# A change to a kernel

A Trainium2 kernel in Tile for eight cores. Each change is traced through the code before it is run; then its result is given, and at the end why.

## The inputs

From the reference program:

~~~python
kernel_name = 'mk_conv_seq_d2_conv_nchw256_57440d'
~~~

The reference program's inputs, by name, type and shape, before any split over the cores:

~~~text
x: bfloat16 [4, 256, 64, 64]
L0_conv_q_weight: bfloat16 [32, 256]
L0_conv_k_weight: bfloat16 [32, 256]
L0_conv_v_weight: bfloat16 [256, 256]
L0_conv_gamma: bfloat16 [1]
L1_conv_wf: bfloat16 [32, 256]
L1_conv_bf: bfloat16 [32]
L1_conv_wg: bfloat16 [32, 256]
L1_conv_bg: bfloat16 [32]
L1_conv_wh: bfloat16 [32, 256]
L1_conv_bh: bfloat16 [32]
L1_conv_wv: bfloat16 [256, 32]
L1_conv_bv: bfloat16 [256]
L1_conv_gamma: bfloat16 [1]
~~~

## The kernel

This version passes the check below.

~~~python
import concourse.bass as bass
import concourse.tile as tile
from concourse import mybir
from concourse.masks import make_identity
from concourse.libnrt import (
    PhysicalAddress,
    get_dma_mask_from_physical,
    logical_to_physical_core_id,
)
F32 = mybir.dt.float32
BF16 = mybir.dt.bfloat16
F16 = mybir.dt.float16
AF = mybir.ActivationFunctionType
OP = mybir.AluOpType
AX = mybir.AxisListType
ET = mybir.EngineType
HALF = 2048
QC = 256
NCH = HALF // QC
MS = 4096.0
PIECE = 512
def input_shard_spec():
    return {"x": (("core_a", "core_b"), None, None, None)}
def kernel(tc, ins, outs):
    nc = tc.nc
    out = outs[0].rearrange("b (t p) h w -> p b t (h w)", p=128)
    x = ins["x"].rearrange("b (t p) h w -> p (b t) (h w)", p=128)
    import contextlib
    with contextlib.ExitStack() as es:
        const = es.enter_context(tc.sbuf_pool(name="const", bufs=1))
        work = es.enter_context(tc.sbuf_pool(name="work", bufs=2))
        ppool = es.enter_context(tc.sbuf_pool(name="pp", bufs=4))
        ps_s = es.enter_context(tc.psum_pool(name="ps_s", bufs=2))
        ps_b = es.enter_context(tc.psum_pool(name="ps_b", bufs=1))
        scratch = {"tags": [0, 1, 2, 3], "n": 0}
        def bank(shape, dt, name, tag=None):
            if tag is None:
                tag = scratch["tags"][scratch["n"] % len(scratch["tags"])]
                scratch["n"] += 1
            return ps_b.tile(shape, dt, name=name, tag=f"b{tag}")
        pid = nc.sync.partition_id()
        half = pid % 2
        identb = const.tile([128, 128], BF16, name="identb")
        identh = const.tile([128, 128], F16, name="identh")
        make_identity(nc, identb[:])
        make_identity(nc, identh[:])
        xsb = const.tile([128, 2, 2 * HALF], BF16, name="xsb")
        qk_nat = const.tile([64, 256], BF16, name="qk_nat")
        fgh_nat = const.tile([96, 256], BF16, name="fgh_nat")
        wv_nat = const.tile([128, 2, 256], BF16, name="wv_nat")
        wv1_nat = const.tile([128, 2, 32], BF16, name="wv1_nat")
        nc.scalar.dma_start(out=qk_nat[0:32], in_=ins["L0_conv_q_weight"][:, :])
        nc.scalar.dma_start(out=qk_nat[32:64], in_=ins["L0_conv_k_weight"][:, :])
        nc.scalar.dma_start(
            out=wv_nat[:],
            in_=ins["L0_conv_v_weight"][:, :].rearrange("(t p) c -> p t c", p=128),
        )
        for j in range(2):
            for h, off in ((0, half * HALF), (1, (1 - half) * HALF)):
                nc.sync.dma_start(
                    out=xsb[:, :, h * HALF + j * 1024 : h * HALF + (j + 1) * 1024],
                    in_=x[:, :, bass.ds(off + j * 1024, 1024)],
                )
        for i, w in enumerate(["wf", "wg", "wh"]):
            nc.sync.dma_start(
                out=fgh_nat[32 * i : 32 * i + 32], in_=ins["L1_conv_" + w][:, :]
            )
        nc.sync.dma_start(
            out=wv1_nat[:],
            in_=ins["L1_conv_wv"][:, :].rearrange("(t p) c -> p t c", p=128),
        )
        gam0 = const.tile([128, 1], BF16, name="gam0")
        gam1 = const.tile([128, 1], BF16, name="gam1")
        nc.sync.dma_start(
            out=gam0[:], in_=ins["L0_conv_gamma"][:].unsqueeze(0).to_broadcast([128, 1])
        )
        nc.sync.dma_start(
            out=gam1[:], in_=ins["L1_conv_gamma"][:].unsqueeze(0).to_broadcast([128, 1])
        )
        bcol = const.tile([128, 4], BF16, name="bcol")
        nc.gpsimd.memset(bcol[:], 0.0)
        nc.sync.dma_start(out=bcol[0:32, 0:1], in_=ins["L1_conv_bf"][:].unsqueeze(1))
        nc.sync.dma_start(out=bcol[64:96, 0:1], in_=ins["L1_conv_bf"][:].unsqueeze(1))
        nc.sync.dma_start(out=bcol[0:32, 1:2], in_=ins["L1_conv_bg"][:].unsqueeze(1))
        nc.sync.dma_start(out=bcol[0:32, 2:3], in_=ins["L1_conv_bh"][:].unsqueeze(1))
        bv_row = const.tile([1, 256], BF16, name="bv_row")
        nc.sync.dma_start(out=bv_row[:], in_=ins["L1_conv_bv"][:].unsqueeze(0))
        gam = const.tile([128, 2], F32, name="gam")
        bias = const.tile([128, 2], F32, name="bias")
        kbias = const.tile([128, 1], F32, name="kbias")
        nc.vector.memset(kbias[:], 0.0)
        nc.vector.memset(kbias[32:33, :], MS)
        nc.vector.memset(kbias[96:97, :], MS)
        bh = const.tile([32, 1], BF16, name="bh")
        def small_vectors():
            nc.vector.tensor_copy(gam[:, 0:1], gam0[:])
            nc.vector.tensor_copy(gam[:, 1:2], gam1[:])
            nc.vector.tensor_copy(bias[:], bcol[:, 0:2])
            nc.vector.memset(bias[32:33, 1:2], MS)
            nc.vector.tensor_copy(bh[:], bcol[0:32, 2:3])
        flag_i = const.tile([1, 1], mybir.dt.int32, name="flag_i")
        ident1 = const.tile([128, 128], F32, name="ident1")
        nc.gpsimd.tensor_copy(ident1[:], identb[:])
        ones = const.tile([128, 1], BF16, name="ones")
        nc.vector.memset(ones[:], 1.0)
        wq = const.tile([128, 2, 128], BF16, name="wq")
        wk = const.tile([128, 2, 192], BF16, name="wk")
        wf = const.tile([128, 2, 128], BF16, name="wf")
        wg = const.tile([128, 2, 128], BF16, name="wg")
        wh = const.tile([128, 2, 32], BF16, name="wh")
        wvT = const.tile([128, 2, 256], BF16, name="wvT")
        wv1 = const.tile([33, 256], F16, name="wv1")
        wv1b = const.tile([32, 256], BF16, name="wv1b")
        qa = const.tile([128, HALF], F16, name="qa")
        ka = const.tile([128, HALF], F16, name="ka")
        sq = const.tile([128, 2, HALF], BF16, name="sq")
        va = const.tile([128, 32, 258], F16, name="va")
        fa = const.tile([128, HALF], F16, name="fa")
        ga = const.tile([128, HALF], F16, name="ga")
        ha = const.tile([128, 32, 34], F16, name="ha")
        y16 = const.tile([128, 2, HALF], F16, name="y16")
        mxall = const.tile([128, 16, 16], F32, name="mxall")
        mx0 = const.tile([128, 16, 16], F32, name="mx0")
        mcol = const.tile([128, NCH, 2, 2], F16, name="mcol")
        gbuf = const.tile([128, 4, 8, 2, PIECE], BF16, name="gbuf")
        for t in (wq, wk, wf, wg):
            nc.vector.memset(t[:], 0.0)
        nc.gpsimd.memset(va[:, :, 256:257], 1.0)
        nc.gpsimd.memset(ga[64:128, :], 0.0)
        nc.gpsimd.memset(ga[96:97, :], MS)
        nc.gpsimd.memset(ha[:, :, 32:34], 1.0)
        def clamp_copy(eng, dst, src):
            eng(dst, src)
        def wt_qk():
            pt = bank([128, 2, 64], BF16, "pt")
            for c in range(2):
                nc.tensor.transpose(
                    pt[:, c, :], qk_nat[:, c * 128 : c * 128 + 128], identb[0:64, 0:64]
                )
            nc.vector.tensor_copy(wq[:, :, 0:32], pt[:, :, 0:32])
            nc.vector.tensor_copy(wq[:, :, 64:96], pt[:, :, 0:32])
            nc.vector.tensor_copy(wk[:, :, 64:96], pt[:, :, 32:64])
        def wt_v():
            pt = bank([128, 2, 256], BF16, "pt")
            for c in range(2):
                for o in range(2):
                    nc.tensor.transpose(
                        pt[:, c, o * 128 : o * 128 + 128],
                        wv_nat[:, o, c * 128 : c * 128 + 128],
                        identb[:],
                    )
            nc.scalar.copy(wvT[:], pt[:])
        def wt_l1():
            pt = bank([128, 2, 96], BF16, "pt")
            for c in range(2):
                nc.tensor.transpose(
                    pt[:, c, :], fgh_nat[:, c * 128 : c * 128 + 128], identb[0:96, 0:96]
                )
            nc.vector.tensor_copy(wf[:, :, 0:32], pt[:, :, 0:32])
            nc.vector.tensor_copy(wf[:, :, 64:96], pt[:, :, 0:32])
            nc.vector.tensor_copy(wg[:, :, 0:32], pt[:, :, 32:64])
            nc.vector.tensor_copy(wh[:], pt[:, :, 64:96])
            pt = bank([32, 256], BF16, "pt")
            for c in range(2):
                nc.tensor.transpose(pt[:, c * 128 : c * 128 + 128], wv1_nat[:, c, :], identb[:])
            nc.vector.tensor_copy(wv1[0:32, :], pt[:])
            nc.vector.tensor_copy(wv1b[:], pt[:])
            pb = bank([1, 256], F32, "pb")
            nc.tensor.matmul(pb[:], bh[:], wv1b[:], start=True, stop=True)
            nc.vector.tensor_tensor(wv1[32:33, :], pb[:], bv_row[:], OP.add)
        def proj_q(j):
            js = slice(j * 512, j * 512 + 512)
            pq = ps_s.tile([128, 512], F32, name="pq", tag="s")
            for c in range(2):
                nc.tensor.matmul(pq[:], wq[:, c, :], xsb[:, c, js], start=(c == 0), stop=(c == 1))
            nc.vector.tensor_copy(qa[:, js], pq[:])
            nc.vector.tensor_tensor(sq[:, 0, js], qa[:, js], qa[:, js], OP.mult)
        def proj_k(j):
            js = slice(j * 512, j * 512 + 512)
            pk = ps_s.tile([128, 512], F32, name="pk", tag="s")
            for h in range(2):
                for c in range(2):
                    nc.tensor.matmul(
                        pk[:],
                        wk[:, c, 64:192] if h == 0 else wk[:, c, 0:128],
                        xsb[:, c, h * HALF + j * 512 : h * HALF + j * 512 + 512],
                        start=(h == 0 and c == 0), stop=(h == 1 and c == 1),
                    )
            nc.scalar.activation(ka[:, js], pk[:], AF.Identity, bias=kbias[:])
            nc.vector.tensor_tensor(sq[:, 1, js], ka[:, js], ka[:, js], OP.mult)
        vorder = [t for j in range(16) for t in (j, 16 + j)]
        def proj_v(i):
            pv = bank([128, 2, 256], F32, "pv")
            t0, t1 = vorder[2 * i], vorder[2 * i + 1]
            for k, t in enumerate((t0, t1)):
                for c in range(2):
                    nc.tensor.matmul(
                        pv[:, k, :], xsb[:, c, t * 128 : t * 128 + 128], wvT[:, c, :],
                        start=(c == 0), stop=(c == 1),
                    )
            eng = nc.vector.tensor_copy if i in (5, 8, 10, 12, 14) else nc.scalar.copy
            eng(va[:, bass.ds(t0, 2, step=16), 0:256], pv[:])
        def norms1():
            pn = bank([128, 2, 16], F32, "pn")
            pn2 = bank([128, 16], F32, "pn2")
            for t in range(16):
                ts = slice(t * 128, t * 128 + 128)
                for dst, a, r in ((pn[:, 0], 0, 0), (pn[:, 1], 1, 0), (pn2[:], 1, 64)):
                    nc.tensor.matmul(
                        dst[:, t : t + 1], sq[r : r + 32, a, ts], ones[r : r + 32, :],
                        start=True, stop=True,
                    )
            nm = work.tile([128, 3], F32, name="nm")
            nc.vector.reduce_max(nm[:, 0:2], pn[:], axis=AX.X)
            nc.vector.reduce_max(nm[:, 2:3], pn2[:], axis=AX.X)
            nc.vector.tensor_tensor(nm[:, 1:2], nm[:, 1:2], nm[:, 2:3], OP.max)
            return nm
        def norms2(nm):
            pr = bank([1, 2, 128], F32, "prn")
            for k in range(2):
                nc.tensor.transpose(pr[:, k, :], nm[:, k : k + 1], ident1[:])
            n2 = work.tile([1, 2], F32, name="n2")
            nc.vector.reduce_max(n2[:], pr[:], axis=AX.X)
            fl = work.tile([1, 1], F32, name="fl")
            nc.vector.tensor_tensor(fl[:], n2[:, 0:1], n2[:, 1:2], OP.mult)
            nc.vector.tensor_scalar(flag_i[:], fl[:], 3600.0, None, OP.is_gt)
        def max_unit(qt, kt, mx, cq, kc, n=64):
            pm = [bank([128, 2, QC], F32, "pm") for r in range(2)]
            for t in range(2):
                q0 = cq * QC + t * 128
                for r in range(2):
                    nc.tensor.matmul(
                        pm[r][:, t, :],
                        qt[64 * r : 64 * r + n, q0 : q0 + 128],
                        kt[64 * r : 64 * r + n, kc * QC : kc * QC + QC],
                        start=True, stop=True,
                    )
            for r in range(2):
                nc.vector.reduce_max(
                    mx[:, 2 * cq : 2 * cq + 2, 2 * kc + r], pm[r][:], axis=AX.X
                )
        def max_rows(qt, mx, c, lo, hi, mc):
            mm = work.tile([128, 2], F32, name="mm", tag="mm", bufs=2)
            nc.vector.reduce_max(mm[:], mx[:, 2 * c : 2 * c + 2, lo:hi], axis=AX.X)
            nc.vector.tensor_scalar(mc, mm[:], -1.0 / MS, None, OP.mult)
            for t in range(2):
                q0 = c * QC + t * 128
                for r in (32, 96):
                    nc.sync.dma_start(
                        out=qt[r : r + 1, q0 : q0 + 128].rearrange("o (p z) -> o p z", z=1),
                        in_=mc[:, t : t + 1],
                    )
        stiles, ptiles, accs = {}, {}, {}
        def S(L, c, j):
            qt, kt = ((qa, ka), (fa, ga))[L]
            s = ps_s.tile([128, 2, 2, QC], F32, name="s", tag="s")
            for jj in range(2):
                for r in range(2):
                    k0 = (2 * j + jj) * 128
                    nc.tensor.matmul(
                        s[:, r, jj, :],
                        kt[64 * r : 64 * r + 64, k0 : k0 + 128],
                        qt[64 * r : 64 * r + 64, c * QC : c * QC + QC],
                        start=True, stop=True,
                    )
            p = ppool.tile([128, 2, 2, QC], BF16, name="p", tag="p")
            nc.scalar.activation(p[:], s[:], AF.Exp)
            ptiles[L, c, j] = p
        def PV0(c, j):
            if j == 0:
                accs[0, c] = [
                    bank([128, 257], F32, f"acc{t}", 2 * (c % 2) + t) for t in range(2)
                ]
            acc, p = accs[0, c], ptiles.pop((0, c, j))
            for t in range(2):
                for r in range(2):
                    for jj in range(2):
                        nc.tensor.matmul(
                            acc[t][:],
                            p[:, r, jj, t * 128 : t * 128 + 128],
                            va[:, 16 * r + 2 * j + jj, 0:257],
                            start=(j == 0 and r == 0 and jj == 0),
                            stop=(j == 7 and r == 1 and jj == 1),
                        )
        def PV1(c, j, tag, first, last):
            if first:
                both = bank([128, 2, 64], F32, "both", tag)
                accs[1, c] = [both[:, t, 0:33] for t in range(2)] + [both]
            acc, p = accs[1, c], ptiles.pop((1, c, j))
            for t in range(2):
                for r in range(2):
                    for jj in range(2):
                        nc.tensor.matmul(
                            acc[t],
                            p[:, r, jj, t * 128 : t * 128 + 128],
                            ha[:, 16 * r + 2 * j + jj, 0:33],
                            start=(first and r == 0 and jj == 0 and t == 0),
                            stop=(last and r == 1 and jj == 1),
                            skip_group_check=True,
                        )
        def norm_out(L, c):
            acc = accs.pop((L, c))
            nv = (256, 33)[L]
            os = []
            for t in range(2):
                rc = work.tile([128, 1], F32, name="rc", tag="rc", bufs=4)
                nc.vector.reciprocal(rc[:], acc[t][:, 256 - 224 * L : 257 - 224 * L])
                o = work.tile([128, nv], F16, name=f"o{L}", tag=f"o{L}", bufs=4)
                if L == 0:
                    rg = work.tile([128, 1], F32, name="rg", tag="rg", bufs=4)
                    nc.vector.tensor_tensor(rg[:], rc[:], gam[:, 0:1], OP.mult)
                    nc.scalar.activation(o[:], acc[t][:, 0:nv], AF.Copy, scale=rg[:])
                else:
                    nc.vector.tensor_scalar(
                        o[:], acc[t][:, 0:nv], rc[:], gam[:, L : L + 1], OP.mult, OP.mult
                    )
                os.append(o)
            return os
        def y_part(c, os):
            cs = slice(c * QC, c * QC + QC)
            pT = bank([128, 2, QC], F16, "pT")
            for t in range(2):
                for h in range(2):
                    nc.tensor.transpose(
                        pT[:, h, t * 128 : t * 128 + 128],
                        os[t][:, h * 128 : h * 128 + 128], identh[:],
                    )
            nc.vector.tensor_tensor(y16[:, :, cs], pT[:], xsb[:, :, cs], OP.add)
        def fgh_part(c):
            cs = slice(c * QC, c * QC + QC)
            pf = bank([128, 2, QC], F32, "pf")
            for w, k in ((wf, 0), (wg, 1)):
                for h in range(2):
                    nc.tensor.matmul(
                        pf[:, k, :], w[:, h, :], y16[:, h, cs], start=(h == 0), stop=(h == 1)
                    )
            ph = bank([128, 2, 32], F32, "ph")
            for t in range(2):
                for h in range(2):
                    q0 = c * QC + t * 128
                    nc.tensor.matmul(
                        ph[:, t, :], y16[:, h, q0 : q0 + 128], wh[:, h, :],
                        start=(h == 0), stop=(h == 1),
                    )
            nc.scalar.activation(ga[0:64, cs], pf[0:64, 1, :], AF.Identity, bias=bias[0:64, 1:2])
            nc.scalar.activation(fa[:, cs], pf[:, 0, :], AF.Identity, bias=bias[:, 0:1])
            nc.vector.tensor_copy(ha[:, 2 * c : 2 * c + 2, 0:32], ph[:])
        order = es.enter_context(
            tc.manual_schedule(engines={ET.PE, ET.Activation, ET.DVE})
        )
        wt_qk()
        wt_v()
        for j in (0, 1):
            proj_q(j)
        for j in (0, 1):
            proj_k(j)
        for j in (2, 3):
            proj_q(j)
        for i in range(4):
            proj_v(i)
        for j in (2, 3):
            proj_k(j)
        for i in range(4, 7):
            proj_v(i)
        nm = norms1()
        for i in range(7, 10):
            proj_v(i)
        norms2(nm)
        for i in range(10, 16):
            proj_v(i)
        small_vectors()
        wt_l1()
        unsafe = nc.values_load(flag_i[:])
        with tc.If(unsafe > 0):
            for c in range(NCH):
                for kc in range(NCH):
                    max_unit(qa, ka, mx0, c, kc)
                max_rows(qa, mx0, c, 0, 16, mcol[:, c, 0, :])
        with tc.collective(
            replica_groups=[list(range(8))], shared_outs=[ga[:], ha[:], gbuf[:]], sems=12
        ) as cc:
            xs, outsem = cc.sems[0:8], cc.sems[8:12]
            def exchange(i):
                gs = slice(i * QC, i * QC + QC)
                for arm in tc.SwitchCoreId([ET.Pool], n=128):
                    me = arm.pa
                    to = PhysicalAddress.from_phys(me.phys ^ 1)
                    mask = get_dma_mask_from_physical(me.phys, me.phys ^ 1)
                    kw = dict(
                        remote_sem=xs[i], pid=to.pnc, routing_id=to.rid, dma_engine_mask=mask
                    )
                    cc.remote_dma(ga[64:96, gs], ga[0:32, gs], **kw)
                    cc.remote_dma(
                        ha[:, 16 + 2 * i : 18 + 2 * i, :].rearrange("p a b -> p (a b)"),
                        ha[:, 2 * i : 2 * i + 2, :].rearrange("p a b -> p (a b)"),
                        **kw,
                    )
                cc.wait_inc(xs[i], 32, acquire=[ga[64:96, gs], ha[:, 16 + 2 * i : 18 + 2 * i, :]])
            now = {"pe": 0.0, "dve": 0.0}
            small = [0]
            def cost(pe, dve):
                now["pe"] += pe
                if dve:
                    now["dve"] = max(now["dve"], now["pe"]) + dve
            def x0_part(os, tag):
                px = bank([33, QC], F16, "px", tag)
                for t in range(2):
                    nc.tensor.transpose(px[:, t * 128 : t * 128 + 128], os[t][:], identh[:])
                x0 = work.tile([33, QC], F16, name="x0", tag="x0")
                nc.vector.tensor_copy(x0[:], px[:])
                return x0
            ots = {}
            def out_part(c, x0, tag):
                i = c // 2
                whole = i in ots
                if not whole:
                    ots[i] = work.tile([128, 2, PIECE], BF16, name="ot", tag="ot", bufs=4)
                ot = ots[i]
                po = bank([128, 2, QC], F32, "po", tag)
                for h in range(2):
                    nc.tensor.matmul(
                        po[:, h, :], wv1[:, h * 128 : h * 128 + 128], x0[:], start=True, stop=True
                    )
                o0 = (c % 2) * QC
                nc.vector.tensor_tensor(
                    ot[:, :, o0 : o0 + QC], po[:], y16[:, :, c * QC : c * QC + QC], OP.add
                )
                if not whole:
                    return
                nc.sync.dma_start(out=out[:, 0, :, i * PIECE : i * PIECE + PIECE], in_=ot[:])
                for arm in tc.SwitchCoreId([ET.Pool], n=256):
                    lg, node = arm.logical, arm.node_id_4
                    root = logical_to_physical_core_id(lg - lg % 8, node)
                    if lg % 8 == 0:
                        inc = 0
                        for r in range(1, 8):
                            src = logical_to_physical_core_id(lg + r, node)
                            inc += get_dma_mask_from_physical(src, root).bit_count()
                        cc.wait_inc(outsem[i], inc, acquire=[gbuf[:, i]])
                        for r in range(1, 8):
                            n0 = (r % 2) * HALF + i * PIECE
                            nc.gpsimd.dma_start(
                                out=out[:, r // 2, :, n0 : n0 + PIECE], in_=gbuf[:, i, r]
                            )
                    else:
                        to = PhysicalAddress.from_phys(root)
                        cc.remote_dma(
                            gbuf[:, i, lg % 8].rearrange("p a b -> p (a b)"),
                            ot[:].rearrange("p a b -> p (a b)"),
                            remote_sem=outsem[i],
                            pid=to.pnc, routing_id=to.rid,
                            dma_engine_mask=get_dma_mask_from_physical(arm.pa.phys, root),
                        )
            early = [0, 1]
            segs = [(0, "A"), (1, "A"), (2, "F"), (0, "B"), (3, "F"), (1, "B")]
            segs += [(c, "F") for c in range(4, NCH)]
            keys = {"A": range(NCH - 1), "B": range(NCH - 1, NCH), "F": range(NCH)}
            steps = [(0, c, c, "F", j, j == 0, j == 7) for c in range(NCH) for j in range(8)]
            first = {}
            for i, (c, ph) in enumerate(segs):
                first[i] = len(steps)
                for j in keys[ph]:
                    steps.append((1, i, c, ph, j, j == keys[ph][0], j == keys[ph][-1]))
            N0 = 8 * NCH
            def rows(c, ph):
                ks = keys[ph]
                max_rows(
                    fa, mxall, c, 2 * ks[0], 2 * ks[-1] + 2, mcol[:, c, int(ph == "B"), :]
                )
                cost(0, 0.35)
            saved, wts = {}, {}
            def weights(c):
                d = work.tile([128, 2], F32, name="d", tag="d")
                e = work.tile([128, 2, 2], F32, name="e", tag="e")
                w = const.tile([128, 2, 2], F32, name=f"w{c}")
                nc.vector.tensor_tensor(d[:], mcol[:, c, 0, :], mcol[:, c, 1, :], OP.subtract)
                for k, sc in ((0, -MS), (1, MS)):
                    nc.vector.tensor_scalar(e[:, k, :], d[:], sc, 0.0, OP.mult, OP.min)
                cost(0, 0.3)
                wts[c] = w
                return lambda: nc.scalar.activation(w[:], e[:], AF.Exp)
            def prescale(c):
                for t in range(2):
                    nc.vector.tensor_scalar(
                        saved[c][:, t, :], saved[c][:, t, :], wts[c][:, 0, t : t + 1], None, OP.mult
                    )
                cost(0, 0.25)
            def save(c):
                both = accs.pop((1, c))[2]
                saved[c] = const.tile([128, 2, 33], F32, name=f"saved{c}")
                nc.vector.tensor_copy(saved[c][:], both[:, :, 0:33])
                cost(0, 0.2)
            def merge(c):
                acc = accs.pop((1, c))
                os = []
                for t in range(2):
                    u = work.tile([128, 33], F32, name="u", tag="u", bufs=4)
                    nc.vector.scalar_tensor_tensor(
                        u[:], acc[t], wts[c][:, 1, t : t + 1], saved[c][:, t, :], OP.mult, OP.add
                    )
                    rc = work.tile([128, 1], F32, name="rc", tag="rc", bufs=4)
                    nc.vector.reciprocal(rc[:], u[:, 32:33])
                    o = work.tile([128, 33], F16, name="o1", tag="o1", bufs=4)
                    nc.vector.tensor_scalar(o[:], u[:], rc[:], gam[:, 1:2], OP.mult, OP.mult)
                    os.append(o)
                cost(0, 0.9)
                return os
            later = []
            def rows_b(c, k):
                rows(c, "B")
                act = weights(c)
                later.append((k + 2, act))
                later.append((k + 4, lambda: prescale(c)))
            fill = []
            for i, (c, ph) in enumerate(segs):
                due = first[i] - 7
                for kc in keys[ph]:
                    start = 8 * (max(c, kc) + 1) + (3 if kc < c else 6)
                    def unit(k, c=c, kc=kc, n=32 if ph == "B" else 64):
                        max_unit(fa, ga, mxall, c, kc, n)
                        cost(0.27, 1.2)
                    fill.append([start, due, unit, False])
                if ph == "B":
                    after = first[segs.index((c, "A"))] + len(keys["A"]) - 2
                    fill.append([after, due, lambda k, c=c: rows_b(c, k), i])
                else:
                    fill.append([0, due, lambda k, c=c, ph=ph: rows(c, ph), i])
                for f in fill:
                    if f[3] is False:
                        f[3] = (i,)
            for n in range(len(fill) - 2, -1, -1):
                fill[n][1] = min(fill[n][1], fill[n + 1][1] - 1)
            def place(f, k):
                fill.remove(f)
                f[2](k)
            def place_fill(k, must):
                ok = []
                for f in fill:
                    waits = not isinstance(f[3], tuple) and any(g[3] == (f[3],) for g in fill)
                    if f[0] <= k and not waits:
                        ok.append(f)
                if ok and (now["dve"] <= now["pe"] + (0.3 if k < N0 else 0.5) or ok[0][1] <= k):
                    place(ok[0], k)
            def finish(i):
                print("DBG finish", i, len([f for f in fill if f[3] in (i, (i,))]), len(fill), now)
                for f in [f for f in fill if f[3] in (i, (i,))]:
                    place(f, first[i])
            def scores(k):
                if k < len(steps):
                    L, i, c, ph, j, fst, lst = steps[k]
                    if L == 1 and fst:
                        finish(i)
                    S(L, c, j)
            scores(0)
            scores(1)
            for k, (L, i, c, ph, j, fst, lst) in enumerate(steps):
                start = now["pe"]
                if L == 0:
                    scratch["tags"] = [2 - 2 * (c % 2), 3 - 2 * (c % 2)]
                    PV0(c, j)
                    scores(k + 2)
                    cost(1.33, 0)
                else:
                    small[0] = (i + 1) % 2
                    scratch["tags"] = [2, 3]
                    scores(k + 2)
                    PV1(c, j, i % 2, fst, lst)
                    cost(0.6, 0)
                due = [e for e in later if e[0] <= k]
                for e in due:
                    later.remove(e)
                    e[1]()
                if not (L == 0 and j == 0):
                    place_fill(k, False)
                if L == 1:
                    now["pe"] = max(now["pe"], start + 0.93)
                if not lst:
                    continue
                if L == 0:
                    os = norm_out(0, c)
                    cost(0, 0.5)
                    def y_step(c=c, os=os):
                        y_part(c, os)
                        cost(0.53, 0.35)
                    def f_step(c=c):
                        fgh_part(c)
                        exchange(c)
                        cost(0.6, 0.2)
                    later += [(k + 2, y_step), (k + 3, f_step)]
                elif ph == "A":
                    save(c)
                else:
                    os = merge(c) if ph == "B" else norm_out(1, c)
                    cost(0, 0.9 if ph == "F" else 0)
                    def x_step(c=c, os=os, k=k):
                        x0 = x0_part(os, small[0])
                        cost(0.15, 0.3)
                        def o_step():
                            out_part(c, x0, small[0])
                            cost(0.3, 0.65)
                        later.append((k + 6, o_step))
                    later.append((k + 3, x_step))
            while later:
                later.pop(0)[1]()
~~~

## The check

Each version is built for the chip and then run in the instruction-level simulator with its race detector on. The run must end, and the outputs must be finite and agree with the reference within bounds. A version can fail by a data race, a semaphore race, a deadlock, NaN or inf, wrong values, a read of memory that it has not written, or a refusal by the build. The simulator fills memory that was never written with NaN and refuses most reads of bytes that still belong to an earlier tile. Tile gives a tile its slot at its first write; tiles of one tag take their slots in the order in which the code first writes them, while other ready work may be reordered; a deadlock over slots is found when the kernel is built.

## Change 1, to the kernel above

~~~diff
--- before.py
+++ after.py
@@ -119,13 +119,14 @@
         ga = const.tile([128, HALF], F16, name="ga")
         ha = const.tile([128, 32, 34], F16, name="ha")
         y16 = const.tile([128, 2, HALF], F16, name="y16")
-        mxall = const.tile([128, 16, 16], F32, name="mxall")
-        mx0 = const.tile([128, 16, 16], F32, name="mx0")
+        mxall = const.tile([128, 16, 17], F32, name="mxall")
+        mx0 = const.tile([128, 16, 8], F32, name="mx0")
         mcol = const.tile([128, NCH, 2, 2], F16, name="mcol")
         gbuf = const.tile([128, 4, 8, 2, PIECE], BF16, name="gbuf")
         for t in (wq, wk, wf, wg):
             nc.vector.memset(t[:], 0.0)
         nc.gpsimd.memset(va[:, :, 256:257], 1.0)
+        nc.gpsimd.memset(mxall[:], -3.0e38)
         nc.gpsimd.memset(ga[64:128, :], 0.0)
         nc.gpsimd.memset(ga[96:97, :], MS)
         nc.gpsimd.memset(ha[:, :, 32:34], 1.0)
@@ -198,7 +199,7 @@
                         pv[:, k, :], xsb[:, c, t * 128 : t * 128 + 128], wvT[:, c, :],
                         start=(c == 0), stop=(c == 1),
                     )
-            eng = nc.vector.tensor_copy if i in (5, 8, 10, 12, 14) else nc.scalar.copy
+            eng = nc.vector.tensor_copy if i > 5 else nc.scalar.copy
             eng(va[:, bass.ds(t0, 2, step=16), 0:256], pv[:])
         def norms1():
             pn = bank([128, 2, 16], F32, "pn")
@@ -356,26 +357,33 @@
             proj_k(j)
         for j in (2, 3):
             proj_q(j)
-        for i in range(4):
-            proj_v(i)
+        proj_v(0)
+        proj_v(1)
         for j in (2, 3):
             proj_k(j)
-        for i in range(4, 7):
-            proj_v(i)
+        proj_v(2)
+        proj_v(3)
         nm = norms1()
-        for i in range(7, 10):
-            proj_v(i)
+        proj_v(4)
+        proj_v(5)
         norms2(nm)
-        for i in range(10, 16):
-            proj_v(i)
-        small_vectors()
-        wt_l1()
         unsafe = nc.values_load(flag_i[:])
         with tc.If(unsafe > 0):
-            for c in range(NCH):
-                for kc in range(NCH):
-                    max_unit(qa, ka, mx0, c, kc)
-                max_rows(qa, mx0, c, 0, 16, mcol[:, c, 0, :])
+            for t in range(16):
+                for jk in range(4):
+                    for r in range(2):
+                        pm = bank([128, 512], F32, "pm")
+                        nc.tensor.matmul(
+                            pm[:],
+                            qa[64 * r : 64 * r + 64, t * 128 : t * 128 + 128],
+                            ka[64 * r : 64 * r + 64, jk * 512 : jk * 512 + 512],
+                            start=True, stop=True,
+                        )
+                        nc.vector.reduce_max(
+                            mx0[:, t, 2 * jk + r : 2 * jk + r + 1], pm[:], axis=AX.X
+                        )
+                if t % 2:
+                    max_rows(qa, mx0, t // 2, 0, 8, mcol[:, t // 2, 0, :])
         with tc.collective(
             replica_groups=[list(range(8))], shared_outs=[ga[:], ha[:], gbuf[:]], sems=12
         ) as cc:
@@ -462,12 +470,42 @@
                 for j in keys[ph]:
                     steps.append((1, i, c, ph, j, j == keys[ph][0], j == keys[ph][-1]))
             N0 = 8 * NCH
+            runs = {}
             def rows(c, ph):
                 ks = keys[ph]
-                max_rows(
-                    fa, mxall, c, 2 * ks[0], 2 * ks[-1] + 2, mcol[:, c, int(ph == "B"), :]
-                )
+                hi = 2 * ks[-1] + 2
+                if c in runs:
+                    assert ph == "F"
+                    nc.vector.reduce_max(mxall[:, 2 * c : 2 * c + 2, 16], runs[c][:], axis=AX.X)
+                    hi = 17
+                    cost(0, 0.6)
+                max_rows(fa, mxall, c, 2 * ks[0], hi, mcol[:, c, int(ph == "B"), :])
                 cost(0, 0.35)
+            def copied_unit(k, c, kc):
+                m = ps_s.tile([128, 2, 2, QC], F32, name="s", tag="s")
+                for t in range(2):
+                    q0 = c * QC + t * 128
+                    for r in range(2):
+                        nc.tensor.matmul(
+                            m[:, r, t, :],
+                            fa[64 * r : 64 * r + 64, q0 : q0 + 128],
+                            ga[64 * r : 64 * r + 64, kc * QC : kc * QC + QC],
+                            start=True, stop=True,
+                        )
+                sb = work.tile([128, 2, 2, QC], BF16, name="sb", tag="sb", bufs=3)
+                nc.scalar.copy(sb[:], m[:])
+                cost(0.27, 0)
+                def fold():
+                    if c not in runs:
+                        runs[c] = const.tile([128, 2, QC], BF16, name=f"run{c}")
+                        nc.vector.tensor_tensor(runs[c][:], sb[:, 0], sb[:, 1], OP.max)
+                        cost(0, 0.34)
+                        return
+                    h = work.tile([128, 2, QC], BF16, name="h", tag="h", bufs=2)
+                    nc.vector.tensor_tensor(h[:], sb[:, 0], sb[:, 1], OP.max)
+                    nc.vector.tensor_tensor(runs[c][:], runs[c][:], h[:], OP.max)
+                    cost(0, 0.67)
+                later.append((k + 2, fold))
             saved, wts = {}, {}
             def weights(c):
                 d = work.tile([128, 2], F32, name="d", tag="d")
@@ -519,7 +557,7 @@
                     def unit(k, c=c, kc=kc, n=32 if ph == "B" else 64):
                         max_unit(fa, ga, mxall, c, kc, n)
                         cost(0.27, 1.2)
-                    fill.append([start, due, unit, False])
+                    fill.append([start, due, unit, False, (c, kc)])
                 if ph == "B":
                     after = first[segs.index((c, "A"))] + len(keys["A"]) - 2
                     fill.append([after, due, lambda k, c=c: rows_b(c, k), i])
@@ -541,8 +579,14 @@
                         ok.append(f)
                 if ok and (now["dve"] <= now["pe"] + (0.3 if k < N0 else 0.5) or ok[0][1] <= k):
                     place(ok[0], k)
+                    ok = ok[1:]
+                extra = [f for f in ok if len(f) == 5 and f[4][0] not in early]
+                if k < N0 - 2 and k % 2 and len(ok) > 1 and extra:
+                    old = [f for f in extra if f[4][0] in runs]
+                    f = (old or extra[-1:])[0]
+                    fill.remove(f)
+                    copied_unit(k, *f[4])
             def finish(i):
-                print("DBG finish", i, len([f for f in fill if f[3] in (i, (i,))]), len(fill), now)
                 for f in [f for f in fill if f[3] in (i, (i,))]:
                     place(f, first[i])
             def scores(k):
@@ -566,6 +610,12 @@
                     scores(k + 2)
                     PV1(c, j, i % 2, fst, lst)
                     cost(0.6, 0)
+                if k < 5:
+                    proj_v(6 + 2 * k)
+                    proj_v(7 + 2 * k)
+                elif k == 5:
+                    small_vectors()
+                    wt_l1()
                 due = [e for e in later if e[0] <= k]
                 for e in due:
                     later.remove(e)
~~~

### Trace

1. Hunks in order.
 - `mxall` widens to [128,16,17], `mx0` shrinks to [128,16,8], and a gpsimd memset fills `mxall` with -3.0e38.
 - `proj_v` evacuates on vector for `i > 5`.
 - The prologue keeps only `proj_v(0..5)`; `small_vectors` and `wt_l1` leave it.
 - The `If` body becomes 16x4x2 single-bank maxima into `mx0`.
 - New `runs`, `copied_unit` (tag "s" in `ps_s`, tags "sb" and "h" in `work`, `run{c}` in `const`) and a `rows` that folds column 16.
 - Fill units gain a fifth field `(c, kc)`.
 - `place_fill` gains a copied branch; a print goes.
 - The loop issues `proj_v(6+2k)`, `proj_v(7+2k)` for k<5, and the L1 setup at k=5.

2. Is `va` written before PV0 reads it? `vorder` gives `proj_v(i)` the slots i and 16+i. `PV0(0,j)` reads `16 * r + 2 * j + jj`, so it needs i = 2j and 2j+1. The prologue supplies i=0..5, which covers j=0,1,2. Step 0 adds 6,7 for j=3; step 2 adds 10,11 for j=5; step 4 adds 14,15 for j=7. Each write is issued at least three steps before its read, and Tile then orders the read behind it. Column 256 comes from the early gpsimd memset.

3. Do the PSUM tags collide with the live accumulators during c=0? `PV0(0,0)` puts acc in tags 0 and 1 (`2 * (c % 2) + t`). At c=0 `scratch["tags"]` is [2,3], so `pv`, both `pt` tiles and `pb` take 2 or 3. Each is read out by DVE right after its matmuls, and none is held across another use of its tag. A `pv` is 2x256x4 = 2048 B, one bank. At c=1 acc takes 2 and 3, whose last users (step 5) are already evacuated in program order.

4. Who needs the L1 setup? `gam` is first read in `norm_out(0, 0)` after k=7. `wf`, `wg`, `wh` and `bias` are first read in `f_step` at k=7+3=10. `wv1` is read only in `out_part`. All are written at k=5. Inside that call, `bh` is written by `small_vectors` before the `pb` matmul reads it. The source DMAs stand far above.

5. The `If` body. t=0, jk=0: r=0 and r=1 take consecutive tags, hence different banks for the two row halves. The output is 512 fp32, one bank. `mx0[:, t, 2*jk+r]` runs over columns 0..7, and `max_rows(qa, mx0, t // 2, 0, 8, ...)` on odd t reads rows 2c and 2c+1, both complete. Last trip, t=15: column 7, block 7, in range. The DMA changes `qa` rows 32 and 96 only for query blocks t-1 and t, which no later t reads. No `proj_v` output is used here. 128 bank calls leave the rotation where it was.

6. Copied unit shapes. `m` is [128,2,2,256] fp32 = 4 KiB, the same as `s`, so the tag does not grow: 2x2 banks plus 4 from `ps_b` make 8. `m[:, r, t, :]` puts r in its own bank, so the two row tiles write different banks. For t=1, `start=True` clears the bits of the bank but not the data of t=0, as the Trainium skill's PSUM page says, and each group is one matmul, so nothing accumulates afterwards. `sb[:, 0]` is [t, key] for r=0; the max with `sb[:, 1]` keeps [128,2,256], and the reduce gives [128,2] into `mxall[:, 2*c:2*c+2, 16]`. ScalarE reads PSUM and writes bf16 to SBUF; the DVE max reads two SBUF inputs on the same partitions. All legal.

7. Can the extra "s" tile deadlock under the fixed order? Around step k the first writes are S(k+1), S(k+2), m, S(k+3). m takes the slot of S(k+1), freed by its exp, which stands earlier on ScalarE. S(k+3) takes the slot of S(k+2), freed by its exp, also before the copy of m. S(k+4) waits for the copy, which needs only m's matmuls and an `sb` slot. Copies occur at odd k; each fold is issued at k+2 before `place_fill`, so at most one `sb` is waiting when a new one is taken, against three slots. `h` is consumed by the next DVE instruction. No cycle.

8. Can `rows(c)` run before a pending fold? The copied branch removes the unit from `fill` at once, while the fold comes at k+2, and `waits` looks only at `fill`. So a gap is conceivable. For every F segment, the unit kc=7 has start 8*(7+1)+6 = 70. Copies need `k < N0 - 2`, so the last odd one is k=61 with its fold at 63. `rows(c)` must wait for the kc=7 unit, at 70 or later; the forced `finish(2)` comes in `scores(78)`, at step 76. So all folds precede every F row. Closed by the start formula.

9. Are the operands of a copied unit ready? `f_step(c)`, with `exchange(c)` and its acquire, runs at 8(c+1)+2; starts are at least 8(max(c,kc)+1)+3. So `fa` and both halves of `ga` have been written. `fa` rows 32 and 96 are still zero, since `rows(c)` comes later, so n=64 adds nothing. Early segments (c=0,1) are excluded by `not in early`, which also satisfies `assert ph == "F"`.

10. Unwritten `mxall` entries. Skipped units leave columns at -3.0e38 from the memset, and column 16 is read only if `c in runs`, after its reduce. At least the kc=7 columns are real, so the maximum stays real. Early A reads 0..13, B reads 14..15, all from `max_unit`.

11. Does bf16 rounding of the maximum hurt? The row is only a shift, and with one pass it cancels between numerator and the ones column. The error is about 2^-9 of the maximum; overflow of the exp would need scores in the tens of thousands. The passing row is already rounded to F16. Inputs are not shown, but such scores look unlikely after projections.

12. List handling. Rows entries have four fields, so `len(f) == 5` picks units; `ok = ok[1:]` drops the placed one, so `fill.remove(f)` always finds its entry. `later` is iterated through the copy `due`. SBUF growth is about 6 KiB runs, 6 KiB sb and 2 KiB h; a rough total near 180 KB is well under 208 KiB.

13. Weighing. No fault was found. The riskiest new access is the delayed fold into `runs[c]` read by `rows`, closed by `start = 8 * (max(c, kc) + 1) + ...` for kc=7 against `k < N0 - 2`. Next is `va` filled inside the loop, closed by `proj_v(6 + 2 * k)`. The remaining risk is numerical, from the bf16 maximum. The forecast is that the version passes.

Verdict before the run: it passes the check (chance of passing: 84 in 100).

### Result

The version passed the check.

## Why change 1 passed

A near version read memory that it had not written, or went out of bounds:

~~~text
concourse.bass_interp.WorkerFailure: Worker process crashed during simulation: 1 (exit code 1), 5 (exit code 1), 6 (exit code 1)
Worker 1 raised RuntimeError: Attempt to read data for sbuf tensor mxall_177 (id: 40) accessed memory that's partially uninitialized
(The other workers' errors are in this exception's `raised`, and on stderr.)
~~~

From that version to this one:

~~~diff
--- before.py
+++ after.py
@@ -127,4 +127,5 @@
             nc.vector.memset(t[:], 0.0)
         nc.gpsimd.memset(va[:, :, 256:257], 1.0)
+        nc.gpsimd.memset(mxall[:], -3.0e38)
         nc.gpsimd.memset(ga[64:128, :], 0.0)
         nc.gpsimd.memset(ga[96:97, :], MS)
@@ -587,5 +588,4 @@
                     copied_unit(k, *f[4])
             def finish(i):
-                print("DBG finish", i, len([f for f in fill if f[3] in (i, (i,))]), len(fill), now)
                 for f in [f for f in fill if f[3] in (i, (i,))]:
                     place(f, first[i])
~~~

The weak point is the row maximum of a query block whose units were partly diverted. `copied_unit` sends its scores to `sb` and `runs[c]` and writes nothing to columns `2 * kc + r` of `mxall`. For such a block, `rows` writes the folded maximum to column 16 and sets `hi = 17`. `max_rows` then reads columns 0 to 16, the diverted pairs included.

`nc.gpsimd.memset(mxall[:], -3.0e38)` keeps that read legal: each diverted pair holds a finite value too low to win, and column 16 carries the maximum of the diverted units. No diverted unit has kc = 7, because those start at step 70 and diversion needs `k < N0 - 2`, so columns 14 and 15 are real.

The near version differs by this memset and one print. Its message names the tensor, `mxall_177`, as "partially uninitialized". The read is likely the `reduce_max` in `max_rows` for a block in `runs`, since the message prints no instruction. The rule, that a read of never-written bytes like this one stops the run, comes from the stated check and the message.

The late fold is safe too. The last diversion is at k = 61 and its fold at 63, while `rows` for a full segment waits for a unit that starts at 70.

On a chip. No chip run of this version is shown, and a pass in the simulator leaves that open.

The trace in hindsight. The forecast was right. Step 10 decided it: it named the skipped columns, the memset and column 16, which is what the near version's run confirms. Step 13 ranked the delayed fold and then `va` as riskiest, and left the memset out of its ranking.

One figure of step 12 is too high: it counts 6 KiB for `runs`, but blocks 0 and 1 are excluded and the units of block 7 start at step 67 or later, after the last diversion at 61. So at most five blocks, 5 KiB, are made; the conclusion about space is unchanged.

Recounted: starts of 70, last fold at 63, `scores(78)` at step 76, 128 bank calls, 6 KiB of `sb` and 2 KiB of `h` all hold.

Step 11 rested on a guess about scores, since the inputs are not printed; the pass settles that doubt for the check's inputs. The space total in step 12 was only rough; the build accepted it.

To carry over. When a change diverts some producers of a buffer that is still reduced over its whole range, check that every skipped column gets a neutral value before the first read, and that the diverted result is folded in before the reduction.
